# A change to a kernel

A Trainium2 kernel in raw Bass. Each change is traced through the code before it is run; then its result is given, and at the end why.

## The inputs

From the reference program:

~~~python
kernel_name = 'mk_adaln_ffn_d1_seqx_r4_637a3e'
_drawn_inputs = setup_inputs
def setup_inputs(seed: int=0):
    np.random.seed(seed)
    _w = jnp.asarray
    def _rec_inputs():
        import jax
        import jax.numpy as jnp
        _rk = jax.random.key(seed)
        x = -0.000125 + 0.9999 * jax.random.normal(jax.random.fold_in(_rk, 1), (32, 64, 256), jnp.float32)
        _lenS = 64 - jax.random.randint(jax.random.fold_in(_rk, 7), (32,), 0, max(1, 64 // 4) + 1, jnp.int32)
        _lenS2 = 64 - jax.random.randint(jax.random.fold_in(_rk, 8), (32,), 0, max(1, 64 // 4) + 1, jnp.int32)
        cond_1024 = jax.random.uniform(jax.random.fold_in(_rk, 11), (32, 256), jnp.float32, 0.0, 0.999927)
        return (x, cond_1024)
    x, cond_1024 = _rec_inputs()
    def _L0_cond_setup():
        import jax, jax.numpy as jnp
        import numpy as np
        DT = 0.001
        key = jax.random.key(seed)
        k1, k2 = jax.random.split(key)
        inputs = jax.random.normal(k1, (16, 512, 256), dtype=jnp.float32)
        initial_state = jax.random.uniform(k2, (16, 256), dtype=jnp.float32)
        return {'inputs': inputs, 'initial_state': initial_state}
    _L0_cond_all = _L0_cond_setup()
    _L0_cond_in = {k: v for k, v in _L0_cond_all.items() if k in ()}
    del _L0_cond_all
    def _L0_ffn_setup():
        import jax, jax.numpy as jnp
        import numpy as np
        HID, FFN, E, K = (256, 1024, 8, 2)
        CAP_FACTOR = 1.25
        key = jax.random.key(seed)
        k1, k2, k3, k4 = jax.random.split(key, 4)
        B, T = (4, 512)
        x = jax.random.normal(k1, (B, T, HID), dtype=jnp.float32)
        router_w = jax.random.normal(k2, (E, HID), dtype=jnp.float32) * 0.02
        w1 = jax.random.normal(k3, (E, HID, FFN), dtype=jnp.float32) * 0.02
        w2 = jax.random.normal(k4, (E, FFN, HID), dtype=jnp.float32) * 0.02
        return {'x': x, 'router_w': router_w, 'w1': w1, 'w2': w2}
    _L0_ffn_all = _L0_ffn_setup()
    _L0_ffn_in = {k: v for k, v in _L0_ffn_all.items() if k in ('router_w', 'w1', 'w2')}
    del _L0_ffn_all
    return {'x': x, 'cond_1024': cond_1024, 'L0_ffn_router_w': _L0_ffn_in['router_w'], 'L0_ffn_w1': _L0_ffn_in['w1'], 'L0_ffn_w2': _L0_ffn_in['w2']}
def setup_inputs(seed=0):
    import zlib
    import numpy as np
    out = dict(_drawn_inputs(seed))
    spreads = {}
    factors = {}
    for name, (base, spread) in spreads.items():
        noise = np.random.default_rng([zlib.crc32(name.encode()), seed]).standard_normal(out[name].shape)
        drawn = base * np.exp(spread * noise) if base else spread * noise
        out[name] = jnp.asarray(drawn.astype(out[name].dtype))
    for name, factor in factors.items():
        out[name] = (out[name] * factor).astype(out[name].dtype)
    return out
~~~

## The kernel

This version passes the check below. Parts that the changes do not touch are left out, as marked.

~~~python
from contextlib import ExitStack
import concourse.bass as bass
import numpy as np
from concourse import mybir
F32 = mybir.dt.float32
F32R = mybir.dt.float32r
BF16 = mybir.dt.bfloat16
I32 = mybir.dt.int32
U32 = mybir.dt.uint32
ALU = mybir.AluOpType
ACT = mybir.ActivationFunctionType
AX_X = mybir.AxisListType.X
P = 128
DT = np.float32(0.001)
SPIKE = float(np.float32(1.0) / DT)
TOP_K = 2
CAP_FACTOR = 1.25
HALF_ULP = 2.0 ** -25
RUN_MAX = 0.49
FAR = 4096.0
def adaln_ffn_kernel(nc, x, cond, router_w, w1, w2, out):
    B, T, H = x.shape
    E, _, FFN = w1.shape
    N = B * T
    TILES = N // P
    BPT = P // T
    KC = H // P
    FC = FFN // P
    CH = FC // 2
    CAP = max(1, int(CAP_FACTOR * N / E * TOP_K))
    ST = 2
    SLOTS = ST * P
    PAIRS = P
    HALF = PAIRS // 2
    EVENTS = P
    JM = 8
    D = E // 2
    JE = 3
    LANES = EVENTS + JE - 1
    MI = 3
    X_MAX = RUN_MAX / (T * float(DT)) - 0.05
    PARTS = ((0, 10), (10, TILES))
    WARM_START = 8
    WARM = (3, 3, 3, 3)
    POOL_TILES = 1
    XG = TILES // 2
    GW = 2 * H
# ... lines 48 to 50 left out
    x_in_rows = x.rearrange("b t c -> (b t) c")
    w1_rows = w1.rearrange("e h f -> (e h) f")
    with ExitStack() as ctx:
        def sb(name, shape, dt=F32):
            return ctx.enter_context(nc.sbuf_tensor(name, shape, dt))
        def psum(name, shape, dt=F32):
            return ctx.enter_context(nc.psum_tensor(name, shape, dt))
        def sem(name):
            return ctx.enter_context(nc.semaphore(name))
# ... lines 60 to 69 left out
        eight = sb("eight", [P, JM])
        part = sb("part", [P, 1])
        slot_no = sb("slot_no", [P, ST])
        key_diag = sb("key_diag", [P, KC, P], BF16)
# ... lines 74 to 89 left out
        RING = 4
# ... lines 91 to 93 left out
        XW = H + 4
# ... lines 95 to 99 left out
        before = sb("before", [P, TILES + 1])
# ... lines 101 to 131 left out
        PI = 4
# ... lines 133 to 140 left out
        pair_map = sb("pair_map", [P, ST, E, HALF], BF16)
        w1_index = sb("w1_index", [P, D], I32)
        w1_got = sb("w1_got", [P, D, FFN])
        w2_sb = sb("w2_sb", [P, E, FC, H])
        hT = spare_theta[:, 0:2 * FC * PAIRS].rearrange(
# ... lines 146 to 158 left out
        NV = 1 + 1 + ST + 1 + 2 * ST * E + ST * TOP_K
# ... lines 160 to 185 left out
        GQ = 4
        NQ = TILES // GQ
        V = 28
        g_gcol = sb("g_gcol", [P, GQ])
        g_XT = spare_sb[:, :, :].rearrange("p j c -> p (j c)").rearrange("p (k n) -> p k n", k=KC)
        w2_flat = w2_sb[:, :, :, :].rearrange("p e f c -> p (e f c)")
        size = 2 * KC * FFN
        g_w1 = w2_flat[:, 0:size].rearrange("p (s k f) -> p s k f", s=2, k=KC)
        g_w2 = w2_flat[:, size:2 * size].rearrange("p (s f c) -> p s f c", s=2, f=FC)
        g_h = w1_got[:, :, :].rearrange("p d f -> p (d f)").rearrange("p (f n) -> p f n", f=FC)
        g_acc = x_sb
        bank = [psum(f"bank{i}", [P, 512]) for i in range(8)]
# ... lines 198 to 214 left out
        x_seen = sem("x_seen")
        counted = sem("counted")
        cums = sem("cums")
        floored = sem("floored")
        diffs = sem("diffs")
        act_set = sem("act_set")
        info_set = sem("info_set")
        prefixed = sem("prefixed")
        slots_set = sem("slots_set")
        slotted = sem("slotted")
        slotted2 = sem("slotted2")
        far_set = sem("far_set")
        far_in = sem("far_in")
        inactive_set = sem("inactive_set")
        limit_set = sem("limit_set")
        chan_set = sem("chan_set")
        has_set = sem("has_set")
        off_set = sem("off_set")
        ev_info_set = sem("ev_info_set")
        info_copied = sem("info_copied")
        compactT = sem("compactT")
        spikesT_out = sem("spikesT_out")
        spikesT_out2 = sem("spikesT_out2")
        informed = sem("informed")
        keyed_mm = sem("keyed_mm")
        logits = sem("logits")
        shift_set = sem("shift_set")
        exps = sem("exps")
        chose = sem("chose")
        ranked = sem("ranked")
        routes = sem("routes")
        placed = sem("placed")
        maps_set = sem("maps_set")
        info_set2 = sem("info_set2")
        mapped = sem("mapped")
        map_out = sem("map_out")
        combined = sem("combined")
        out_set = sem("out_set")
        rows_clear = sem("rows_clear")
        index_set = sem("index_set")
        rows_in = sem("rows_in")
        y_ready = sem("y_ready")
        pairs_mapped = sem("pairs_mapped")
        few_in = sem("few_in")
        indexed = sem("indexed")
        pair_mm = sem("pair_mm")
        paired = sem("paired")
        w1_in = [sem(f"w1_in{i}") for i in range(D)]
        h_ready = sem("h_ready")
        h_done = sem("h_done")
        y_set = sem("y_set")
        y_hi_set = sem("y_hi_set")
        y_lo_set = sem("y_lo_set")
        added = sem("added")
        summed_up = sem("summed_up")
        verdict_mm = sem("verdict_mm")
        verdict_set = sem("verdict_set")
        warm_set = sem("warm_set")
        warmed = sem("warmed")
        turned = sem("turned")
        turned_out = sem("turned_out")
        gx_in = sem("gx_in")
        g_vec = sem("g_vec")
        g_rates = sem("g_rates")
        g_cums = sem("g_cums")
        g_xts = sem("g_xts")
        g_logits = sem("g_logits")
        g_max = sem("g_max")
        g_exps = sem("g_exps")
        g_hot = sem("g_hot")
        g_ranks = sem("g_ranks")
        g_routed = sem("g_routed")
        w_in = [sem("w_in0"), sem("w_in1")]
        h_mm = sem("h_mm")
        h_act = sem("h_act")
        y_mm = sem("y_mm")
        y_add = sem("y_add")
        out_done = sem("out_done")
        CUM = [bank[i] for i in (0, 1, 2, 6)]
        DIF = [bank[3 + i] for i in range(3)]
        within_ps = bank[7][:, 32:32 + TILES]
        total_ps_s = bank[7][:, 64:64 + TILES]
        slotsT_ps = [bank[k][:, 0:SLOTS] for k in range(KC)]
        info_ps = bank[6][:, 32:32 + ST * 3].rearrange("p (t i) -> p t i", t=ST)
        keyed_ps = [bank[2 + t][:, 0:H] for t in range(ST)]
        logit_s = bank[4][:, 0:ST * E].rearrange("p (t e) -> p t e", t=ST)
        rank_ps_s = bank[5][:, 0:ST * 2 * E].rearrange("p (t e) -> p t e", t=ST)
        place_ps = bank[4][:, 64:64 + ST * 2 * E].rearrange("p (t e) -> p t e", t=ST)
        pair_ps = bank[0][:, 32:32 + PI * D].rearrange("p (d i) -> p d i", d=D)
        verdict_ps = bank[6][0:1, 0:1]
        MAP = [bank[i][:, 0:MI] for i in (0, 1, 6, 7)]
        OUT = [bank[t][:, 0:H] for t in range(ST)]
        HID = [[bank[2], bank[3]], [bank[4], bank[5]]]
        Y = [bank[6][:, 0:H], bank[7][:, 0:H]]
        csum = bank[0][:, 0:KC * P].rearrange("p (k n) -> p k n", k=KC)
        logit = bank[1][:, 0:E]
        rank_ps = bank[2][:, 0:TOP_K * E]
        total_ps = bank[3][:, 0:TOP_K * E]
        block = ctx.enter_context(nc.Block())
        @block.sync
        def _(sp):
            sp.dma_start(cond3[0:B, :], cond).then_inc(small_in, 16)
            for g in range(XG):
                sp.dma_start(x_sb[:, 2 * g:2 * g + 2, :], x_tiles[:, 2 * g:2 * g + 2, :]).then_inc(x_in[g], 16)
            for e in range(E):
                if e == E - 2:
                    for d in range(D):
                        sp.wait_ge(w1_in[d], 16)
                sp.dma_start(w2_sb[:, e, :, :], w2[e].rearrange("(f p) c -> p f c", p=P)).then_inc(w2_in[e], 16)
            for g in range(XG):
                sp.wait_ge(x_in[g], 16)
            sp.dma_start(out_tiles, x_sb[:, :, :]).then_inc(copied, 16)
            sp.wait_ge(copied, 16)
            sp.wait_ge(verdict_set, 1)
            with sp.If(sp.value_load(verdict[0:1, 0:1]) != P * NV):
                sp.wait_ge(added, 16 * ST)
                with sp.Fori(0, TILES) as j:
                    sp.wait_ge(g_rates, j + 1)
                    sp.dma_start(g_x[:, :], x_tiles[:, bass.ds(j, 1), :].rearrange("p a c -> p (a c)")).then_inc(gx_in, 16)
                with sp.Fori(0, E // 2) as pair:
                    for side in range(2):
                        e = pair * 2 + side
                        sp.wait_ge(y_mm, pair * (2 * NQ) + 1)
                        sp.dma_start(g_w1[:, side, :, :], w1[bass.ds(e, 1), :, :].rearrange("e (k p) f -> p (e k) f", p=P)).then_inc(w_in[side], 16)
                        sp.dma_start(g_w2[:, side, :, :], w2[bass.ds(e, 1), :, :].rearrange("e (k p) c -> p (e k) c", p=P)).then_inc(w_in[side], 16)
                sp.wait_ge(y_add, E * NQ * GQ + 1)
                sp.dma_start(out_tiles, g_acc[:, :, :]).then_inc(out_done, 16)
                sp.wait_ge(out_done, 16)
            sp.wait_ge(added, 16 * ST)
        @block.gpsimd
        def _(pool):
            g = nc.gpsimd
            g.memset(ones_b[:, :], 1.0).then_inc(ones_set, 1)
            g.memset(ident3[:, :], 0.0).then_inc(consts, 1)
            g.memset(cum_seq[:, :], 1.0).then_inc(consts, 1)
            g.memset(step_seq[:, :], 0.0).then_inc(consts, 1)
            g.memset(cum_tile[:, :], 1.0).then_inc(consts, 1)
            g.memset(ident[:, :], 0.0).then_inc(consts, 1)
            pool.wait_ge(consts, 5)
            for i in range(3):
                g.affine_select(out=ident3[i * B:(i + 1) * B, :], in_=ident3[i * B:(i + 1) * B, :],
                                compare_op=ALU.not_equal, fill=1.0, base=0, pattern=[[-1, B]],
                                channel_multiplier=1).then_inc(masks, 1)
            pool.wait_ge(masks, 3)
            for m in (cum_seq, cum_tile):
                g.affine_select(out=m[:, :], in_=m[:, :], compare_op=ALU.is_ge, fill=0.0, base=0,
                                pattern=[[1, P]], channel_multiplier=-1).then_inc(consts, 1)
            g.affine_select(out=step_seq[:, :], in_=step_seq[:, :], compare_op=ALU.not_equal, fill=1.0, base=0,
                            pattern=[[-1, P]], channel_multiplier=1).then_inc(consts, 1)
            pool.wait_ge(consts, 8)
            g.memset(cum_seq[0:T, T:P], 0.0).then_inc(masks, 1)
            g.affine_select(out=step_seq[:, :], in_=step_seq[:, :], compare_op=ALU.not_equal, fill=-1.0, base=1,
                            pattern=[[-1, P]], channel_multiplier=1).then_inc(consts, 1)
            pool.wait_ge(consts, 9)
            g.memset(step_seq[0:T, T:P], 0.0).then_inc(masks, 1)
            g.affine_select(out=ident[:, :], in_=ident[:, :], compare_op=ALU.not_equal, fill=1.0, base=0,
                            pattern=[[-1, P]], channel_multiplier=1).then_inc(masks, 1)
            def numbers(out, pattern, base=0, step=0):
                return g.iota(out, pattern, base=base, channel_multiplier=step,
                              allow_small_or_imprecise_dtypes=True)
            g.memset(odd_from[:, :], 0.0).then_inc(consts, 1)
            numbers(slot1[:, :], [[1, SLOTS]], 1).then_inc(slot1_set, 1)
            numbers(spikes[:, :, H], [[0, TILES]], step=1).then_inc(masks, 1)
            numbers(spikes[:, :, H + 1], [[1, TILES]]).then_inc(masks, 1)
            g.memset(carry[:, :], 1.0).then_inc(masks, 1)
            g.memset(x_bound[:, :], -X_MAX).then_inc(masks, 1)
            g.memset(before[:, 0:1], 0.0).then_inc(masks, 1)
            numbers(lane_no[:, :], [[1, LANES]], 1 - JE).then_inc(masks, 1)
            numbers(eight[:, :], [[1, JM]]).then_inc(masks, 1)
            numbers(part[:, :], [[0, 1]], step=1).then_inc(masks, 1)
            numbers(far_index[:, :], [[0, 1]], N).then_inc(far_set, 1)
            numbers(slot_no[:, :], [[P, ST]], step=1).then_inc(masks, 1)
            numbers(desc[:, :], [[-1, E]], E).then_inc(masks, 1)
            g.memset(first_two[:, :], 0.0).then_inc(consts, 1)
            g.memset(faults[:, 1:2], 0.0).then_inc(masks, 1)
            g.memset(offset[:, 0:E:2], -FAR).then_inc(masks, 1)
            g.memset(offset[:, 1:E:2], float(H) - FAR).then_inc(masks, 1)
            pool.wait_ge(consts, 11)
            g.memset(odd_from[:, 1:E:2], HALF / P).then_inc(masks, 1)
            g.memset(first_two[:, 0:1], 1.0).then_inc(masks, 1)
            g.memset(first_two[:, E + 1:E + 2], 1.0).then_inc(masks, 1)
            pool.wait_ge(slot1_set, 1)
            for k in range(KC):
                g.affine_select(out=key_diag[:, k, :], in_=slot1[:, k * P:(k + 1) * P], compare_op=ALU.is_equal,
                                fill=0.0, base=0, pattern=[[-1, P]], channel_multiplier=1).then_inc(masks, 1)
            g.memset(x_rows[:, :, :], 0.0).then_inc(rows_clear, 1)
            pool.wait_ge(far_set, 1)
            pool.wait_ge(rows_clear, 1)
            g.indirect_dma_start(
                out=x_rows[:, 0, :], out_offset=None, in_=x_in_rows[:, :],
                in_offset=bass.IndirectOffsetOnAxis(ap=far_index[:, 0:1], axis=0),
                bounds_check=N - 1, oob_is_err=False, compute_op=ALU.bypass).then_inc(far_in, 16)
            pool.wait_ge(slots_set, 2)
            for j in range(TILES - POOL_TILES, TILES):
                g.tensor_scalar(to_slot[:, j, :], slot1[:, :], slot_of[:, j:j + 1], None, ALU.is_equal).then_inc(slotted2, 1)
            pool.wait_ge(chan_set, ST)
            g.tensor_scalar(has[:, :, :], chan[:, :, 0:JE], 0.0, None, ALU.is_gt).then_inc(has_set, 1)
            pool.wait_ge(has_set, 1)
            g.tensor_tensor(off_has[:, :, :, :], has[:, :, :].unsqueeze(2).to_broadcast([P, ST, E, JE]),
                            offset[:, :].unsqueeze(1).unsqueeze(3).to_broadcast([P, ST, E, JE]), ALU.mult).then_inc(off_set, 1)
            def gather(d):
                pool.wait_ge(cleared, d + 1)
                pool.wait_ge(indexed, d + 1)
                g.indirect_dma_start(
                    out=w1_got[:, d, :], out_offset=None, in_=w1_rows[:, :],
                    in_offset=bass.IndirectOffsetOnAxis(ap=w1_index[:, d:d + 1], axis=0),
                    bounds_check=E * H - 1, oob_is_err=False, compute_op=ALU.bypass).then_inc(w1_in[d], 16)
            for d in range(D):
                gather(d)
            pool.wait_ge(far_in, 16)
            pool.wait_ge(rows_clear, 1)
            pool.wait_ge(index_set, 1)
            for t in range(ST):
                g.indirect_dma_start(
                    out=x_rows[:, t, :], out_offset=None, in_=x_in_rows[:, :],
                    in_offset=bass.IndirectOffsetOnAxis(ap=out_index[:, t:t + 1], axis=0),
                    bounds_check=N - 1, oob_is_err=False, compute_op=ALU.bypass).then_inc(rows_in, 16)
            pool.wait_ge(copied, 16)
            for t in range(ST):
                pool.wait_ge(out_set, t + 1)
                g.indirect_dma_start(
                    out=out_rows[:, :], out_offset=bass.IndirectOffsetOnAxis(ap=out_index[:, t:t + 1], axis=0),
                    in_=ffn_out[:, t, :], in_offset=None, bounds_check=N - 1, oob_is_err=False,
                    compute_op=ALU.bypass).then_inc(added, 16)
            pool.wait_ge(added, 16 * ST)
        MASKS = 24
        @block.tensor
        def _(pe):
            def keep_warm(n):
                for _ in range(n):
                    nc.tensor.matmul(bank[2][:, 0:4 * P], ones_b[:, :],
                                     ones_b[:, :].unsqueeze(1).to_broadcast([P, 4, P]), start=True, stop=True)
            def cumulate(g):
                if g < 2:
                    pe.wait_ge(first_rates, g + 1)
                else:
                    pe.wait_ge(rates, g - 1)
                if g >= len(CUM):
                    pe.wait_ge(floored, g - len(CUM) + 1)
                nc.tensor.matmul(CUM[g % 4][:, 0:GW], cum_seq[:, :],
                                 rate[:, g % RING, :, :].rearrange("p j c -> p (j c)"),
                                 start=True, stop=False)
                pe.wait_ge(theta_set, 2)
                for i in range(2):
                    j = 2 * g + i
                    mm = nc.tensor.matmul(CUM[g % 4][:, i * H:(i + 1) * H],
                                          spread[:, BPT * j:BPT * (j + 1), :].rearrange("k b t -> k (b t)"),
                                          theta3[:, :], start=False, stop=(i == 1))
                mm.then_inc(cums, 1)
            def difference(g):
                pe.wait_ge(floored, g + 1)
                if g == 2:
                    pe.wait_ge(router_out, 1)
                if g >= 3:
                    pe.wait_ge(counted, 2 * (g - 2))
                nc.tensor.matmul(DIF[g % 3][:, 0:GW], step_seq[:, :],
                                 floors[:, g % RING, :, :].rearrange("p j c -> p (j c)"),
                                 start=True, stop=True).then_inc(diffs, 1)
            def count_active(part):
                lo, hi = PARTS[part]
                pe.wait_ge(act_set, part + 1)
                pe.wait_ge(masks, MASKS)
                nc.tensor.matmul(within_ps[:, lo:hi], cum_tile[:, :], active[:, lo:hi], start=True, stop=True)
                nc.tensor.matmul(total_ps_s[:, lo:hi], ones_b[:, :], active[:, lo:hi], start=True, stop=True).then_inc(prefixed, 1)
            pe.wait_ge(ones_set, 1)
            keep_warm(WARM_START)
# ... lines 481 to 492 left out
            def compact_tile(j):
                if j < TILES - POOL_TILES:
                    pe.wait_ge(slotted, j + 1)
                else:
                    pe.wait_ge(slotted2, j + 1 - (TILES - POOL_TILES))
                for k in range(KC):
                    mm = nc.tensor.matmul(slotsT_ps[k], spikes[:, j, k * P:(k + 1) * P], to_slot[:, j, :],
                                          start=(j == 0), stop=(j == TILES - 1))
                return mm
            for j in range(4):
                compact_tile(j)
# ... lines 504 to 507 left out
            pe.wait_ge(router3_set, 1)
            pe.wait_ge(info_set, len(PARTS))
            def take_info(t):
                for j in range(TILES):
                    mm = nc.tensor.matmul(info_ps[:, t, :], to_slot[:, j, t * P:(t + 1) * P], spikes[:, j, H:H + 3],
                                          start=(j == 0), stop=(j == TILES - 1))
                mm.then_inc(informed, 1)
# ... lines 515 to 525 left out
                    mm = nc.tensor.matmul(keyed_ps[t][:, k * P:(k + 1) * P], spikesT[:, k, t * P:(t + 1) * P],
                                          key_diag[:, k, :], start=True, stop=True)
            mm.then_inc(keyed_mm, 1)
            def count_slots(dst, src):
                for t in range(ST):
                    mm = nc.tensor.matmul(dst[:, t, :], cum_tile[:, :], src[:, t, :], start=True, stop=(t == 0))
                    for before_t in range(t):
                        mm = nc.tensor.matmul(dst[:, t, :], ones_b[:, :], src[:, before_t, :],
                                              start=False, stop=(before_t == t - 1))
                return mm
            pe.wait_ge(chose, 1)
            count_slots(rank_ps_s, chosen).then_inc(ranked, 1)
            nc.tensor.matmul(place_ps[:, 0, :], ones_b[:, :], odd_from[:, :], start=True, stop=False)
            pe.wait_ge(routes, 1)
            for t in range(ST):
                if t:
                    nc.tensor.matmul(place_ps[:, t, :], ones_b[:, :], odd_from[:, :], start=True, stop=False)
                    nc.tensor.matmul(place_ps[:, t, :], ones_b[:, :], routed[:, 0, :], start=False, stop=False)
                for u in range(ST):
                    nc.tensor.matmul(place_ps[:, t, E + 1::2], ones_b[:, :], routed[:, u, E::2],
                                     start=False, stop=False, skip_group_check=True)
                mm = nc.tensor.matmul(place_ps[:, t, :], cum_tile[:, :], routed[:, t, :], start=False, stop=True)
            mm.then_inc(placed, 1)
            def make_map(d):
                n = 0
                if d == 0:
                    pe.wait_ge(ev_info_set, MI)
                for e in (2 * d, 2 * d + 1):
                    pe.wait_ge(maps_set, e + 1)
                    for t in range(ST):
                        for i in range(JE):
                            at = JE - 1 - i
                            mm = nc.tensor.matmul(MAP[d], ev_lane[:, t, e, at:at + EVENTS], ev_info[:, t, e, i, :],
                                                  start=(n == 0), stop=(n == 2 * ST * JE - 1))
                            n += 1
                mm.then_inc(mapped, 1)
            def take_pairs():
                pe.wait_ge(info_set2, 1)
                pe.wait_ge(pairs_mapped, E)
                for d in range(D):
                    for side in range(2):
                        at = slice(side * HALF, (side + 1) * HALF)
                        for t in range(ST):
                            mm = nc.tensor.matmul(pair_ps[at, d, :], pair_map[:, t, 2 * d + side, :], pair_info[:, t, :, 2 * d + side],
                                                  start=(t == 0), stop=(t == ST - 1))
                mm.then_inc(pair_mm, 1)
            def hidden(d):
                pe.wait_ge(w1_in[d], 16)
                pe.wait_ge(map_out, d + 1)
                for half in range(2):
                    if d >= 2:
                        pe.wait_ge(h_done, 2 * (d - 2) + half + 1)
                    for i in range(CH):
                        f = half * CH + i
                        mm = nc.tensor.matmul(HID[d % 2][half][:, i * PAIRS:(i + 1) * PAIRS],
                                              w1_got[:, d, f * P:(f + 1) * P], ev_pair[:, d, :], start=True, stop=True)
                    mm.then_inc(h_ready, 1)
            def project(d):
                pe.wait_ge(map_out, D)
                if d >= 2:
                    pe.wait_ge(y_set, d - 1)
                for f in range(FC):
                    if f % CH == 0:
                        pe.wait_ge(h_done, 2 * d + f // CH + 1)
                    for side in range(2):
                        if f == 0:
                            pe.wait_ge(w2_in[2 * d + side], 16)
                        at = slice(side * HALF, (side + 1) * HALF)
                        mm = nc.tensor.matmul(Y[d % 2][at, :], hT[:, d % 2, f, at], w2_sb[:, 2 * d + side, f, :],
                                              start=(f == 0), stop=(f == FC - 1))
                mm.then_inc(y_ready, 1)
            def combine(d):
                pe.wait_ge(paired, d + 1)
                if d == D - 1:
                    pe.wait_ge(y_set, d + 1)
                    for t in range(ST):
                        nc.tensor.matmul(OUT[t], to_out[:, d, t * P:(t + 1) * P].bitcast(F32), y[:, d % 2, :],
                                         start=False, stop=True).then_inc(combined, 1)
                else:
                    pe.wait_ge(y_hi_set, d + 1)
                    pe.wait_ge(y_lo_set, d + 1)
                    for t in range(ST):
                        nc.tensor.matmul(OUT[t], to_out[:, d, t * P:(t + 1) * P], y_hi[:, d % 2, :], start=(d == 0), stop=False)
                        nc.tensor.matmul(OUT[t], to_out[:, d, t * P:(t + 1) * P], y_lo[:, d % 2, :],
                                         start=False, stop=False).then_inc(combined, 1)
            for d in range(D):
                make_map(d)
                keep_warm(WARM[d])
            hidden(0)
            project(0)
            take_pairs()
            hidden(1)
            hidden(2)
            project(1)
            combine(0)
            hidden(3)
            project(2)
            combine(1)
# ... lines 624 to 629 left out
            with pe.If(pe.value_load(verdict[0:1, 0:1]) != P * NV):
# ... lines 631 to 649 left out
                with pe.Fori(0, E // 2) as pair:
                    for side in range(2):
                        with pe.Fori(0, NQ) as q:
                            step = (pair * 2 + side) * NQ + q
                            pe.wait_ge(w_in[side], pair * 32 + 32)
                            for f in range(FC):
                                if f < 2:
                                    pe.wait_ge(h_act, step * FC + 1)
                                else:
                                    pe.wait_ge(h_act, step * FC + f)
                                for k in range(KC):
                                    mm = nc.tensor.matmul(bank[f % 2][:, 0:GQ * P], g_w1[:, side, k, f * P:(f + 1) * P],
                                                          g_XT[:, k, bass.ds(q * (GQ * P), GQ * P)],
                                                          start=(k == 0), stop=(k == KC - 1))
                                mm.then_inc(h_mm, 1)
# ... lines 665 to 672 left out
        def _(act):
# ... lines 674 to 676 left out
            def clear_got(d):
                nc.scalar.copy(w1_got[:, d, :], zero1[:, 0:1].to_broadcast([P, FFN])).then_inc(cleared, 1)
            act.wait_ge(warm_set, 2)
            clear_got(0)
# ... lines 681 to 688 left out
            def take_spikes(g):
                act.wait_ge(diffs, g + 1)
                for i in range(2):
                    j = 2 * g + i
                    nc.scalar.activation(spikes[:, j, 0:H], DIF[g % 3][:, i * H:(i + 1) * H], ACT.Copy,
                                         accum_out=count[:, j:j + 1]).then_inc(counted, 1)
# ... lines 695 to 698 left out
            def gelu(d):
                if d >= 2:
                    act.wait_ge(y_ready, d - 1)
                for half in range(2):
                    act.wait_ge(h_ready, 2 * d + half + 1)
                    nc.scalar.activation(hT[:, d % 2, half * CH:(half + 1) * CH, :].rearrange("p f n -> p (f n)"),
                                         HID[d % 2][half][:, 0:CH * PAIRS], ACT.Gelu, scale=SPIKE).then_inc(h_done, 1)
            act.wait_ge(compactT, 1)
            nc.scalar.copy(spikesT[:, 0, :], slotsT_ps[0]).then_inc(spikesT_out, 1)
# ... lines 708 to 721 left out
            def round_y(d):
                act.wait_ge(y_set, d + 1)
                if d >= 2:
                    act.wait_ge(combined, ST * (d - 1))
                nc.scalar.copy(y_hi[:, d % 2, :], y[:, d % 2, :]).then_inc(y_hi_set, 1)
# ... lines 727 to 744 left out
        def _(dve):
            v = nc.vector
            steps = [0]
            def link(ins):
                steps[0] += 1
                ins.then_inc(vec, 1)
                dve.wait_ge(vec, steps[0])
            def loose(ins):
                steps[0] += 1
                ins.then_inc(vec, 1)
# ... lines 755 to 768 left out
            def take_rates(g):
                dve.wait_ge(x_in[g], 16)
                v.tensor_scalar(rate[:, g % RING, :, :], x_sb[:, 2 * g:2 * g + 2, :], 0.0, float(DT),
                                ALU.max, ALU.mult).then_inc(rates, 1)
            def mark_active(part):
                lo, hi = PARTS[part]
                dve.wait_ge(counted, hi)
                v.tensor_scalar(active[:, lo:hi], count[:, lo:hi], 0.5, None, ALU.is_gt).then_inc(act_set, 1)
                v.tensor_copy(spikes[:, lo:hi, H + 2], count[:, lo:hi]).then_inc(info_set, 1)
            def take_slots(part, maps=()):
                lo, hi = PARTS[part]
                dve.wait_ge(act_set, part + 1)
                dve.wait_ge(masks, MASKS)
                dve.wait_ge(prefixed, part + 1)
                loose(v.tensor_tensor_scan(before[:, lo + 1:hi + 1], carry[:, lo:hi], total_ps_s[:, lo:hi],
                                           before[:, lo:lo + 1] if part else 0.0, ALU.mult, ALU.add))
                for j in maps[0:1]:
                    map_slots(j)
                dve.wait_ge(vec, steps[0])
                loose(v.tensor_tensor(rank_t[:, lo:hi], within_ps[:, lo:hi], before[:, lo:hi], ALU.add))
                for j in maps[1:2]:
                    map_slots(j)
                dve.wait_ge(vec, steps[0])
                v.tensor_tensor(slot_of[:, lo:hi], rank_t[:, lo:hi], active[:, lo:hi], ALU.mult).then_inc(slots_set, 1)
                for j in maps[2:3]:
                    map_slots(j)
                dve.wait_ge(slots_set, part + 1)
            def map_slots(j):
                v.tensor_scalar(to_slot[:, j, :], slot1[:, :], slot_of[:, j:j + 1], None, ALU.is_equal).then_inc(slotted, 1)
            dve.wait_ge(router_t, 1)
            v.tensor_copy(routerT[:, :, :], bank[5][:, 0:KC * E].rearrange("p (k e) -> p k e", k=KC)).then_inc(router_out, 1)
            for g in range(XG):
# ... lines 801 to 803 left out
                v.tensor_scalar(floors[:, g % RING, :, :].rearrange("p j c -> p (j c)"), CUM[g % 4][:, 0:GW],
                                0.0, None, ALU.is_ge).then_inc(floored, 1)
                if g + 2 < XG:
                    take_rates(g + 2)
                dve.wait_ge(vec, steps[0])
                if g == 0:
                    dve.wait_ge(router_out, 1)
                    loose(v.tensor_scalar(router_s[:, :, :], routerT[:, :, :], SPIKE, None, ALU.mult))
                if g == 1:
                    loose(v.tensor_copy(router3[:, 0, :, :], router_s[:, :, :]))
# ... lines 814 to 846 left out
            def list_channels(t):
                v.max(chan[:, t, :], keyed_ps[t]).then_inc(chan_set, 1)
# ... lines 849 to 869 left out
            def make_lanes(e):
                for t in range(ST):
                    ins = v.tensor_scalar(ev_lane[:, t, e, :], lane_no[:, :], ev_start[:, t, e:e + 1], None, ALU.is_equal)
                ins.then_inc(maps_set, 1)
            def make_index(d):
                dve.wait_ge(mapped, d + 1)
                link(v.tensor_copy(map_got[:, d, :], MAP[d]))
                v.scalar_tensor_tensor(w1_index[:, d:d + 1], map_got[:, d, 0:1], 2 * d * H - 1 + FAR, map_got[:, d, 1:2],
                                       ALU.add, ALU.add).then_inc(indexed, 1)
            def pair_events(d):
                v.tensor_scalar(ev_pair[:, d, :], slot1[:, 0:PAIRS], map_got[:, d, 2:3], None, ALU.is_equal).then_inc(map_out, 1)
            def take_y(d):
                dve.wait_ge(y_ready, d + 1)
                if d >= 2:
                    dve.wait_ge(combined, ST * (d - 1))
                v.tensor_scalar(y[:, d % 2, :], Y[d % 2], pair_gate[:, d:d + 1], None, ALU.mult).then_inc(y_set, 1)
            def rest_y(d):
                dve.wait_ge(y_hi_set, d + 1)
                v.tensor_tensor(y_lo[:, d % 2, :], y[:, d % 2, :], y_hi[:, d % 2, :], ALU.subtract).then_inc(y_lo_set, 1)
# ... lines 889 to 916 left out
            link(v.tensor_tensor(gate2[:, :], expo[:, :, 1], top_inv[:, :], ALU.mult))
            for k, (dst, gate) in enumerate(((gates_a, gate1), (gates_b, gate2))):
                loose(v.tensor_tensor(dst[:, :, :], kept[:, :, k * E:(k + 1) * E],
                                      gate[:, :].unsqueeze(2).to_broadcast([P, ST, E]), ALU.mult))
# ... lines 921 to 924 left out
            link(v.tensor_copy(pair_info[:, :, 1, :], gates_r[:, :, :]))
            loose(v.tensor_scalar(pair_info[:, :, 3, :], slot_no[:, :].unsqueeze(2).to_broadcast([P, ST, E]), 1.0, None, ALU.add))
            v.tensor_tensor(pair_info[:, :, 2, :], gates_r[:, :, :], pair_info[:, :, 1, :], ALU.subtract).then_inc(info_set2, 1)
            for e in range(E):
                for t in range(ST):
                    ins = v.tensor_scalar(pair_map[:, t, e, :], slot1[:, e % 2 * HALF:(e % 2 + 1) * HALF], pair_at[:, t, e:e + 1],
                                          None, ALU.is_equal)
                ins.then_inc(pairs_mapped, 1)
            dve.wait_ge(pair_mm, 1)
# ... lines 934 to 937 left out
            for d in range(D):
                v.tensor_scalar(to_out[:, d, :], slot1[:, :], pairs[:, d, 3:4], None, ALU.is_equal).then_inc(paired, 1)
            rest_y(0)
            C = 1
            link(v.tensor_scalar(in_range[:, :], cond3[:, :], 0.0, None, ALU.is_ge))
            link(v.scalar_tensor_tensor(theta_r[:, :], cond3[:, :], 1.0, in_range[:, :], ALU.is_lt, ALU.mult))
            link(v.tensor_reduce(theta[:, 0:1], theta_r[:, :], AX_X, ALU.add))
            loose(v.tensor_scalar(faults[0:3 * B, C:C + 1], theta[:, 0:1], -1.0, float(H), ALU.mult, ALU.add))
            C += 1
            loose(v.tensor_scalar(faults[:, C:C + 1], before[:, TILES:TILES + 1], -float(SLOTS), None, ALU.add))
            C += 1
            link(v.tensor_reduce(hits[:, :], has[:, :, :], AX_X, ALU.add))
            loose(v.tensor_tensor(faults[:, C:C + ST], hits[:, :], slot_info[:, :, 2], ALU.not_equal))
            C += ST
            for first, room in ((0, HALF), (1, PAIRS)):
                loose(v.tensor_scalar(faults[:, C:C + ST * D].rearrange("p (t e) -> p t e", t=ST),
                                      places[:, :, first:E:2], -float(room), None, ALU.add))
                C += ST * D
            loose(v.tensor_scalar(faults[:, C:C + ST * E].rearrange("p (t e) -> p t e", t=ST),
                                  places[:, :, E:2 * E], -float(EVENTS), None, ALU.add))
            C += ST * E
            link(v.tensor_reduce(ties[:, :, :], chosen[:, :, :].rearrange("p t (k e) -> p t k e", k=TOP_K), AX_X, ALU.add))
# ... lines 960 to 966 left out
            rest_y(1)
            link(v.tensor_scalar(fine[:, :], faults[:, :], 0.0, None, ALU.is_le))
            v.tensor_reduce(fine_sum[:, :], fine[:, :], AX_X, ALU.add).then_inc(summed_up, 1)
            take_y(2)
# ... lines 971 to 980 left out
            with dve.If(dve.value_load(verdict[0:1, 0:1]) != P * NV):
# ... lines 982 to 986 left out
                def set_up(ins):
                    setup[0] += 1
                    ins.then_inc(turned_out, 1)
                    dve.wait_ge(turned_out, setup[0])
# ... lines 991 to 996 left out
                with dve.Fori(0, TILES) as j:
                    done = [0]
                    def link(ins):
                        done[0] += 1
                        ins.then_inc(g_vec, 1)
                        dve.wait_ge(g_vec, j * V + done[0])
# ... lines 1003 to 1006 left out
                    for k in range(KC):
                        link(v.tensor_tensor(
                            g_c[:, k, :].rearrange("p (b t) -> p b t", b=BPT), csum[:, k, :].rearrange("p (b t) -> p b t", b=BPT),
                            stateT[:, k, bass.ds(j * BPT, BPT)].unsqueeze(2).to_broadcast([P, BPT, T]), ALU.add))
                    link(v.tensor_copy(g_ci[:, :, :], g_c[:, :, :]))
                    link(v.tensor_copy(g_cf[:, :, :], g_ci[:, :, :]))
# ... lines 1013 to 1017 left out
                    for k in range(KC):
                        link(v.tensor_tensor(spk[:, k * BPT:(k + 1) * BPT, 0], fl[:, k * BPT:(k + 1) * BPT, 0],
                                                     floor_stateT[:, k, bass.ds(j * BPT, BPT)], ALU.subtract))
                    v.tensor_scalar(g_xt[:, :, :], g_sp[:, :, :], SPIKE, None, ALU.mult).then_inc(g_xts, 1)
                    dve.wait_ge(g_xts, j + 1)
                    link(v.tensor_copy(g_XT[:, :, bass.ds(j * P, P)], g_xt[:, :, :]))
                    dve.wait_ge(g_logits, j + 1)
                    link(v.tensor_reduce(one(0), logit, AX_X, ALU.max))
                    v.tensor_scalar(one(1), one(0), -1.0, None, ALU.mult).then_inc(g_max, 1)
                    dve.wait_ge(g_exps, j + 1)
                    link(v.tensor_reduce(one(2), g_e[:, :], AX_X, ALU.max))
                    link(v.scalar_tensor_tensor(g_key[:, :], g_e[:, :], one(2), desc[:, :], ALU.is_equal, ALU.mult))
                    link(v.tensor_reduce(one(3), g_key[:, :], AX_X, ALU.max))
                    link(v.tensor_scalar(g_oh[:, 0:E], desc[:, :], one(3), None, ALU.is_equal))
                    link(v.scalar_tensor_tensor(g_e2[:, :], g_oh[:, 0:E], -2.0, g_e[:, :], ALU.mult, ALU.add))
                    link(v.tensor_reduce(one(4), g_e2[:, :], AX_X, ALU.max))
                    link(v.scalar_tensor_tensor(g_key[:, :], g_e2[:, :], one(4), desc[:, :], ALU.is_equal, ALU.mult))
                    link(v.tensor_reduce(one(5), g_key[:, :], AX_X, ALU.max))
                    v.tensor_scalar(g_oh[:, E:2 * E], desc[:, :], one(5), None, ALU.is_equal).then_inc(g_hot, 1)
                    link(v.tensor_tensor(one(6), one(2), one(4), ALU.add))
                    link(v.reciprocal(one(7), one(6)))
# ... lines 1039 to 1044 left out
                    link(v.scalar_tensor_tensor(g_kept[:, :], g_rank[:, :], float(CAP), g_oh[:, :], ALU.is_le, ALU.mult))
                    link(v.tensor_scalar(g_tmp[:, :], g_kept[:, 0:E], one(8), None, ALU.mult))
                    link(v.scalar_tensor_tensor(g_gates[:, bass.ds(j * E, E)], g_kept[:, E:2 * E], one(9), g_tmp[:, :], ALU.mult, ALU.add))
                    assert done[0] == V, done
                v.tensor_copy(g_one[:, 10:11], g_one[:, 9:10]).then_inc(g_routed, 1)
                gates3 = g_gates[:, :].rearrange("p (j e) -> p j e", e=E)
                with dve.Fori(0, E) as e:
                    with dve.Fori(0, NQ) as q:
                        step = e * NQ + q
                        dve.wait_ge(y_add, step * GQ + 1)
                        v.tensor_copy(g_gcol[:, :], gates3[:, bass.ds(q * GQ, GQ), bass.ds(e, 1)].rearrange("p a b -> p (a b)")).then_inc(g_routed, 1)
                        dve.wait_ge(g_routed, step + 2)
                        dve.wait_ge(y_mm, step + 2)
                        for s in range(GQ):
                            a = g_acc[:, bass.ds(q * GQ + s, 1), :].rearrange("p a c -> p (a c)")
                            v.scalar_tensor_tensor(a, bank[2 + s][:, 0:H], g_gcol[:, s:s + 1], a, ALU.mult, ALU.add).then_inc(y_add, 1)
_INS = ["x", "cond_1024", "L0_ffn_router_w", "L0_ffn_w1", "L0_ffn_w2"]
_OUTS = [((32, 64, 256), "float32")]
def kernel(**inputs):
# ... lines 1064 to 1066 left out
    from concourse.bass_utils import run_bass_kernel_spmd as _run
    nc = _bacc.Bacc("TRN2", target_bir_lowering=False, num_devices=1)
    arrays, args = {}, []
    for name in _INS:
        a = _np.ascontiguousarray(inputs[name])
        arrays[f"in_{name}_dram"] = a
        args.append(nc.dram_tensor(f"in_{name}_dram", a.shape, _mybir.dt.from_np(a.dtype), kind="ExternalInput").ap())
    for i, (shape, dtype) in enumerate(_OUTS):
        dt = _mybir.dt.from_np(_np.dtype(dtype))
        args.append(nc.dram_tensor(f"out_{i}_dram", shape, dt, kind="ExternalOutput").ap())
    adaln_ffn_kernel(nc, *args)
    r = _run(nc, [arrays], core_ids=[0])
    return r.results[0]["out_0_dram"]
~~~

## The check

Each version is built for the chip and then run in the instruction-level simulator with its race detector on. The run must end, and the outputs must be finite and agree with the reference within bounds. A version can fail by a data race, a semaphore race, a deadlock, NaN or inf, wrong values, a read of memory that it has not written, or a refusal by the build. The simulator fills memory that was never written with NaN and refuses most reads of bytes that still belong to an earlier tile.

## Change 1, to the kernel above

~~~diff
--- before.py
+++ after.py
@@ -310,6 +310,8 @@
         logit = bank[1][:, 0:E]
         rank_ps = bank[2][:, 0:TOP_K * E]
         total_ps = bank[3][:, 0:TOP_K * E]
+        def halves_of(d):
+            return ((0, FFN // 2), (FFN // 2, FFN)) if d == 0 else ((0, FFN),)
         block = ctx.enter_context(nc.Block())
         @block.sync
         def _(sp):
@@ -319,7 +321,7 @@
             for e in range(E):
                 if e == E - 2:
                     for d in range(D):
-                        sp.wait_ge(w1_in[d], 16)
+                        sp.wait_ge(w1_in[d], 16 * len(halves_of(d)))
                 sp.dma_start(w2_sb[:, e, :, :], w2[e].rearrange("(f p) c -> p f c", p=P)).then_inc(w2_in[e], 16)
             for g in range(XG):
                 sp.wait_ge(x_in[g], 16)
@@ -415,10 +417,11 @@
             def gather(d):
                 pool.wait_ge(cleared, d + 1)
                 pool.wait_ge(indexed, d + 1)
-                g.indirect_dma_start(
-                    out=w1_got[:, d, :], out_offset=None, in_=w1_rows[:, :],
-                    in_offset=bass.IndirectOffsetOnAxis(ap=w1_index[:, d:d + 1], axis=0),
-                    bounds_check=E * H - 1, oob_is_err=False, compute_op=ALU.bypass).then_inc(w1_in[d], 16)
+                for lo, hi in halves_of(d):
+                    g.indirect_dma_start(
+                        out=w1_got[:, d, lo:hi], out_offset=None, in_=w1_rows[:, :],
+                        in_offset=bass.IndirectOffsetOnAxis(ap=w1_index[:, d:d + 1], axis=0), element_offset=lo,
+                        bounds_check=E * H - 1, oob_is_err=False, compute_op=ALU.bypass).then_inc(w1_in[d], 16)
             for d in range(D):
                 gather(d)
             pool.wait_ge(far_in, 16)
@@ -570,9 +573,9 @@
                                                   start=(t == 0), stop=(t == ST - 1))
                 mm.then_inc(pair_mm, 1)
             def hidden(d):
-                pe.wait_ge(w1_in[d], 16)
                 pe.wait_ge(map_out, d + 1)
                 for half in range(2):
+                    pe.wait_ge(w1_in[d], 16 * min(half + 1, len(halves_of(d))))
                     if d >= 2:
                         pe.wait_ge(h_done, 2 * (d - 2) + half + 1)
                     for i in range(CH):
~~~

### Trace

1. Hunks in order.
 - (a) New helper `halves_of(d)`: two column ranges, (0, 512) and (512, 1024), for d = 0, and one range (0, 1024) for d = 1, 2, 3 (FFN = 1024).
 - (b) SP's wait before the w2 load of e = 6 becomes `16 * len(halves_of(d))` on `w1_in[d]`.
 - (c) `gather(d)` issues one indirect DMA per range, writing `w1_got[:, d, lo:hi]` with `element_offset=lo`; each increments `w1_in[d]` by 16.
 - (d) `hidden(d)` drops its single `pe.wait_ge(w1_in[d], 16)` and waits inside the half loop for `16 * min(half + 1, len(halves_of(d)))`.
 - No new buffer, bank or semaphore appears.

2. Hunk (a). The helper is defined after `FFN` and before the block, and the SP, Pool and PE closures use it. D = E // 2 = 4, so d is 0 to 3. The ranges cover [0, 1024) without overlap. This closes at its definition.

3. Hunk (b). For d = 0 the wait is for 32, and two DMAs of 16 each are issued by the one call `gather(0)`. The total increment on `w1_in[0]` is exactly 32, so this wait can be met only when every part of both transfers has landed. For d = 1, 2, 3 the wait is 16 against one DMA of 16. No deadlock arises from SP: its wait depends on Pool, whose `gather` waits on `cleared` and `indexed`, neither of which needs the w2 loads of e = 6 or 7 in the printed lines. The counts agree.

4. Hunk (c), addresses. Does the half-width gather read the right columns? The source is `w1_rows`, [2048, 1024], with the row index from `w1_index[:, 0:1]` on axis 0. The row pitch is that of the source, 1024 elements. With `element_offset=512` the second DMA starts at column 512 of the indexed row and fills 512 elements per partition, matching `out=w1_got[:, 0, 512:1024]`. The last legal row is 2047, so its second half ends at 2047 * 1024 + 1024, the tensor's end. `bounds_check=E * H - 1` still counts rows, and the index is unchanged. The handling of `element_offset` inside the builder is not printed, and nothing visible contradicts this reading.

5. Hunk (c), the bytes before the gather. Out-of-range rows are skipped through `oob_is_err=False`, so the destination must already hold finite values, here zeros. `clear_got(d)` writes all of `w1_got[:, d, :]`, FFN columns, and increments `cleared`. `pool.wait_ge(cleared, d + 1)` stands once before both DMAs and covers both halves. `pool.wait_ge(indexed, d + 1)` likewise covers the index that both read. The two destinations are disjoint, so the DMAs do not conflict with each other. Unwritten memory is ruled out by the clear.

6. Hunk (d), for d = 1, 2, 3. At half 0 the wait is 16 * min(1, 1) = 16, and at half 1 it is 16 * min(2, 1) = 16. One DMA gives 16, the full count. For d = 2 and 3 the new wait precedes the `h_done` wait, which changes no condition. Moving it after `pe.wait_ge(map_out, d + 1)` is harmless too: the first matmul still follows both waits. The middle and last trips hold.

7. Hunk (d), for d = 0, half 0. PE executes `pe.wait_ge(w1_in[0], 16)` and then eight... the count should be taken from the code: FC = 1024 // 128 = 8 and CH = 4, so four matmuls, i = 0 to 3, f = 0 to 3, read `w1_got[:, 0, 0:512]`. Does 16 on `w1_in[0]` show that the first DMA has landed?
 - Pool issues DMA A (columns 0 to 511) and DMA B (columns 512 to 1023) back to back. Inside the `for lo, hi` loop there is no wait between them; the only Pool waits are above the loop.
 - Both do `.then_inc(w1_in[d], 16)` on the same semaphore. So 32 single increments are in flight against a threshold of 16.
 - The Trainium skill, on why a DMA increments by 16, states that each of the 16 SDMA engines posts its own +1 when its share lands, that the engines finish independently, and that when two DMAs in flight share one semaphore a wait for the first's count can pass early because the second's engine completions fill it.
 - In numbers: engines 0 to 14 may have finished A, giving 15, and engine 0 may also have finished its share of B, giving 16. PE is released while engine 15's share of A, some partitions of columns 0 to 511, still holds the zeros of `clear_got`.

8. Could the single Pool queue order A before B? On one engine a strongly ordered +1 follows that engine's earlier writes, but nothing orders the 16 engines against each other, so A's last engine may trail B's first. Same-queue issue therefore does not close the question. The value 16 can be met by increments from either DMA.

9. Does some other wait on PE cover A's completion before the first matmul? The lines before `hidden(0)` are `make_map(d)` and `keep_warm` for d = 0 to 3, waiting on `ev_info_set` and `maps_set`, and then `map_out` ≥ 1 inside `hidden`. `map_out` comes from `pair_events` on DVE, which reads `map_got` and not `w1_got`. `indexed` is produced before the gather starts. None of these is downstream of A's completion. The question of step 7 therefore stays open, and becomes a fault: the wait on 16 is ambiguous.

10. d = 0, half 1: the wait is 32, the full total, so columns 512 to 1023, and by then 0 to 511 too, have landed. Only the half 0 matmuls are exposed.

11. Do other shared semaphores in the kernel follow the same form? `added` has two scatters and is waited for only at 16 * ST = 32; `w_in[side]` gets 16 twice per pair and is waited for at pair * 32 + 32. Those printed waits take the whole sum of DMAs in flight together. The new partial wait on `w1_in[0]` differs from them: it stops in the middle of two outstanding transfers. The printed lines do not show how `rows_in` is waited for, and it is unchanged.

12. Weighing. Addresses, zeroing, SP's count and the d ≥ 1 trips hold, and there is no deadlock, since every threshold can be reached. The fault is PE's wait of 16 on `w1_in[0]`, which increments of either DMA can meet. It is present in the program on every schedule, whereas the stale read of `w1_got` and any wrong value depend on timing. The check runs a race detector, so a semaphore race is forecast as the first failure, with the data race on `w1_got[:, 0, 0:512]` as its consequence. A pass remains possible only if the detector treats the two transfers on Pool's queue as completing in order.

Verdict before the run: it fails with a semaphore race (chance of passing: 14 in 100).

### Result

The version failed with a semaphore race.

~~~text
SemaphoreRace: PE (I-528) waits for semaphore $178 w1_in0 >= 16, which can be met by Pool (I-213) (incremented it to 16) and also by Pool (I-216) (incremented it to 32): on hardware the wait may pass after either.
~~~

## Trying a fix

Step 7 found this fault: I-213 and I-216 are the two Pool DMAs of `gather(0)`, and PE's half 0 wait for 16 on `w1_in0` can be met by either. The second transfer needs its own semaphore, so that both stay in flight together.

~~~diff
--- before.py
+++ after.py
@@ -261,4 +261,5 @@
         paired = sem("paired")
         w1_in = [sem(f"w1_in{i}") for i in range(D)]
+        w1_late = sem("w1_late")
         h_ready = sem("h_ready")
         h_done = sem("h_done")
@@ -322,5 +323,6 @@
                 if e == E - 2:
                     for d in range(D):
-                        sp.wait_ge(w1_in[d], 16 * len(halves_of(d)))
+                        sp.wait_ge(w1_in[d], 16)
+                    sp.wait_ge(w1_late, 16)
                 sp.dma_start(w2_sb[:, e, :, :], w2[e].rearrange("(f p) c -> p f c", p=P)).then_inc(w2_in[e], 16)
             for g in range(XG):
@@ -422,5 +424,5 @@
                         out=w1_got[:, d, lo:hi], out_offset=None, in_=w1_rows[:, :],
                         in_offset=bass.IndirectOffsetOnAxis(ap=w1_index[:, d:d + 1], axis=0), element_offset=lo,
-                        bounds_check=E * H - 1, oob_is_err=False, compute_op=ALU.bypass).then_inc(w1_in[d], 16)
+                        bounds_check=E * H - 1, oob_is_err=False, compute_op=ALU.bypass).then_inc(w1_late if lo else w1_in[d], 16)
             for d in range(D):
                 gather(d)
@@ -576,5 +578,5 @@
                 pe.wait_ge(map_out, d + 1)
                 for half in range(2):
-                    pe.wait_ge(w1_in[d], 16 * min(half + 1, len(halves_of(d))))
+                    pe.wait_ge(w1_late if d == 0 and half else w1_in[d], 16)
                     if d >= 2:
                         pe.wait_ge(h_done, 2 * (d - 2) + half + 1)
~~~

Each of `w1_in[0]` to `w1_in[3]` and `w1_late` now receives 16 from one DMA, and every printed wait asks for that full count. Half 0 therefore follows the first transfer and half 1 the second. SP still waits for all five transfers. The costs are one more semaphore and the possibility that `element_offset`, whose handling is not printed, selects wrong columns behind the race. Both seem less likely than a pass. Chance of passing: 88 in 100.

The patched version passed the check.

The run confirms that the race is gone and that no other fault shows; the patched version was not run on a chip. It cures the fault and gives up nothing of the change: both transfers of `gather(0)` stay in flight together, and half 0 of `hidden(0)` still needs only the first. Of the two costs named before the run, the extra semaphore was certain, since the patch adds it; only wrong columns were a matter of chance. The unprinted handling of `element_offset`, which the forecast named as a risk, did not fail the check. SP's two changed waits were not tested apart from the rest.

## Why change 1 failed

The rule that decides the case is in the message and in the Trainium skill: a count below the total of two outstanding DMAs names neither, because the engines finish independently. Before the change, `w1_in[0]` belonged to one DMA, so 16 was its full total and covered all 1024 columns.

A chip would be exposed too: the skill reports stale data on trn2 from a shared semaphore. Here half 0 could multiply zeros left by `clear_got` (not run).

The trace in hindsight. The forecast was right. Steps 7 to 9 decided it and hold: two DMAs share the count, queue order does not separate them, and no other wait on PE covers the first. The message settles the doubt in step 12 whether the checker would treat the two Pool transfers as ordered: it does not. Step 4 rested on the builder's unprinted handling of `element_offset`; the patched version keeps that operand and passes the check. No second fault showed.

To carry over. When two DMAs, such as the parts of a split transfer, increment one semaphore, and the second's increments are ordered neither after the first's nor after the wait, a wait for less than the total does not show which of them has landed. Wait for the total, give each DMA that is waited for separately its own semaphore, or issue the later DMA only after the earlier one's full count has arrived or after the wait has passed.
